# A change to a kernel

A Trainium2 kernel in raw Bass. Each change is traced through the code before it is run; then its result is given, and at the end why.

## The inputs

From the reference program:

~~~python
kernel_name = 'mk_decoder_postln_d1_seqx_r8_0cf0f8'
~~~

The reference program's inputs, by name, type and shape:

~~~text
x: float32 [4, 256, 256]
ctx_2048: float32 [4, 256, 256]
mask_Bx1xS2_ff0: float32 [4, 1, 256]
L0_attn_Wqkv: float32 [768, 256]
L0_attn_b_qkv: float32 [768]
L0_attn_Wout: float32 [256, 256]
L0_attn_b_out: float32 [256]
L0_ffn_w_fc: float32 [640, 256]
L0_ffn_w_proj: float32 [256, 640]
~~~

## The kernel

This version passes the check below. Parts that the changes do not touch are left out, as marked.

~~~python
from contextlib import ExitStack
import numpy as np
import concourse.bass as bass
from concourse import mybir
F32 = mybir.dt.float32
BF16 = mybir.dt.bfloat16
FP16 = mybir.dt.float16
I32 = mybir.dt.int32
ALU = mybir.AluOpType
ACT = mybir.ActivationFunctionType
AX = mybir.AxisListType
P = 128
B, S, D, H = 4, 256, 256, 16
HD = D // H
T = B * S
TB = T // P
DC = D // P
F = 640
FC = F // P
HALF = T // 2
HC = P // HD
PAIRS = H // 2
GROUPS = H // 4
PRODUCTS = [(0, 0), (0, 1), (1, 0), (1, 1), (0, 2), (2, 0)]
ROW_BIAS = HD * len(PRODUCTS)
ROW_MAX = ROW_BIAS + 3
ROWS = ROW_MAX + 3
TRI = P + 2 * P
MASKED = -1.0e9
LN_EPS = 1e-5
FP8_MAX = 448.0
FP8_EPS = 1e-12
EXPONENT = 0x7F800000
FP8_SMALLEST = 2.0 ** -6
H_SCALE = 0.25
BANK_SM, BANK_ST, BANK_O, BANK_Y = 0, 4, 6, 7
F1_BANKS = (6, 7, 0, 1)
P_SLOTS = 8
def decoder_kernel(nc, x_nat, x_tr, ctx_in, mask_in, w_qk, b_qk, w_v, b_v, w_out, b_out, w_fc, w_proj,
                   alibi, out):
    es = ExitStack()
    with es:
        def sb(name, shape, dt=F32):
            return es.enter_context(nc.sbuf_tensor(name, shape, dt))
        def sem(name):
            return es.enter_context(nc.semaphore(name))
        xT = sb("xT", [P, DC, T])
        x_res = sb("x_res", [P, TB, D])
# ... lines 49 to 54 left out
        wfc = sb("wfc", [P, DC, F])
        wpj = sb("wpj", [P, FC, D])
        wfc_t = sb("wfc_t", [P, DC, F], FP16)
        wpj_t = sb("wpj_t", [P, FC, D], FP16)
        w_low = sb("w_low", [P, FC * D], FP16)
        kv_ctx = sb("kv_ctx", [P, TB, D])
# ... lines 61 to 63 left out
        ident = sb("ident", [P, P], BF16)
        ident_f = sb("ident_f", [P, P])
        mask_qk = sb("mask_qk", [P, 2, P], BF16)
        mask_kq = sb("mask_kq", [P, 2, P], BF16)
# ... lines 68 to 70 left out
        stack_q = sb("stack_q", [P, B * H * S], BF16)
        stack_k = sb("stack_k", [P, B * H * S], BF16)
        v_nat = sb("v_nat", [P, TB, D])
        v_b = sb("v_b", [P, 2, H, 2 * HD])
        negm3 = sb("negm3", [P, H, 3])
        negm = sb("negm", [P, 2, H])
        negm_r = sb("negm_r", [P, 2, 2, H])
        negm_p = sb("negm_p", [P, 2, P // H, H], BF16)
        negm_T = sb("negm_T", [3 * H, S], BF16)
        pT = sb("pT", [P, P_SLOTS, TRI])
        o_raw = sb("o_raw", [P, GROUPS, S])
        rden = sb("rden", [P, 2, H])
# ... lines 83 to 91 left out
        sc = sb("sc", [P, 32])
# ... lines 93 to 111 left out
        magic = xT[:].rearrange("p c (a n) -> p (c a) n", n=D)
        xy = kv_ctx
        ps = es.enter_context(nc.psum_tensor("ps", [P, 8, 512], F32))
        ld = {n: sem("ld_" + n) for n in (
            "xT0", "xT1", "wqk", "bqk", "x", "wv", "bv", "bo", "wo", "wfc", "wpj", "ctx", "mask")}
        consts = sem("consts")
        pool_step = sem("pool_step")
        xres_done = sem("xres_done")
# ... lines 120 to 124 left out
        v_mm, v_done, vb_done = sem("v_mm"), sem("v_done"), sem("vb_done")
        smax_mm, smax_red, mparts, mT_mm, mT_done, mrows = (sem(n) for n in (
            "smax_mm", "smax_red", "mparts", "mT_mm", "mT_done", "mrows"))
        st_mm, exp_done, pv_mm, o_copied = sem("st_mm"), sem("exp_done"), sem("pv_mm"), sem("o_copied")
        ot_mm, rden_done, o_done, oT_mm, oT_done, y_mm, r1_done = (sem(n) for n in (
            "ot_mm", "rden_done", "o_done", "oT_mm", "oT_done", "y_mm", "r1_done"))
        stat_done, aggr_done = sem("stat_done"), sem("aggr_done")
# ... lines 132 to 137 left out
        kvq_done, tern_done, ctx_scaled, kv_scaled, kv_clipped, kv_magic = (sem(n) for n in (
            "kvq_done", "tern_done", "ctx_scaled", "kv_scaled", "kv_clipped", "kv_magic"))
# ... lines 140 to 145 left out
        stored = sem("stored")
        def wait(eng, s, value):
            if isinstance(value, int) and value <= 0:
                return
            eng.wait_ge(s, value)
        def cols(b, i, first, count):
            at = (b * H + i) * S + first
            return slice(at, at + count) if isinstance(b, int) else bass.ds(at, count)
        def blocks(b):
            return slice(2 * b, 2 * b + 2) if isinstance(b, int) else bass.ds(2 * b, 2)
        def block(b, i):
            return slice(2 * b + i, 2 * b + i + 1) if isinstance(b, int) else bass.ds(2 * b + i, 1)
        def diag(bank):
            return ps[:, bank, :].rearrange("p (a c) -> p a c", c=2 * P)[:, :, 0:P]
        units = [(half, j) for half in range(2) for j in range(4)]
        def unit_part(n, i):
            half, j = units[n]
            return parts[:, i, j // 2, 2 * half:2 * half + 2, (j % 2) * S:(j % 2 + 1) * S]
        def head(i):
            return HC * (i % 2) + i // 2
        blk_ctx = es.enter_context(nc.Block())
        @blk_ctx.sync
        def _(sp):
# ... lines 169 to 175 left out
            for b in range(B):
                for qk, stack in ((0, stack_q), (1, stack_k)):
                    sp.wait_ge(qk_p2, 4 * (b // 2) + 2 * qk + 2)
                    for g, pair in enumerate(PRODUCTS):
                        sp.dma_start(stack[HD * g:HD * (g + 1), cols(b, 0, 0, H * S)],
                                     parts[:, pair[qk], qk, b, :]).then_inc(stacked[b], 16)
            sp.dma_start(maskb[:], mask_in.rearrange("b a n -> (a b) n").partition_broadcast(P))\
                .then_inc(ld["mask"], 16)
            def max_rows(b):
                sp.wait_ge(mT_done, b + 1)
                sp.dma_start(stack_q[ROW_MAX:ROW_MAX + 3, cols(b, 0, 0, H * S)], negm_T[:]).then_inc(mrows, 16)
            for b in range(B):
                max_rows(b)
            out_v = out.rearrange("b (c p) n -> p (b c) n", p=P)
            for n in range(B):
                sp.wait_ge(y_done, 2 * n + 2)
                sp.dma_start(out_v[:, 2 * n:2 * n + 2, :], y_out[:, 2 * n:2 * n + 2, :]).then_inc(stored, 16)
            sp.wait_ge(stored, 16 * (TB // 2))
        @blk_ctx.gpsimd
        def _(pool):
            steps = [0]
            def step(ins):
                steps[0] += 1
                ins.then_inc(pool_step, 1)
                pool.wait_ge(pool_step, steps[0])
            nc.gpsimd.memset(ones_b[:], 1.0).then_inc(consts, 1)
            nc.gpsimd.memset(v_b[:], 1.0)
            nc.gpsimd.memset(expo[:], -0.5)
            nc.gpsimd.memset(negm_p[:], 0.0)
            nc.gpsimd.memset(ident_f[:], 0.0)
            nc.gpsimd.memset(mask_qk[:], 0.0)
            step(nc.gpsimd.memset(mask_kq[:], 0.0))
            nc.gpsimd.affine_select(out=ident_f[:], in_=ident_f[:], compare_op=ALU.not_equal, fill=1.0,
                                    base=0, pattern=[[-1, P]], channel_multiplier=1)
            nc.gpsimd.affine_select(out=mask_qk[:], in_=mask_qk[:], compare_op=ALU.is_ge, fill=MASKED,
                                    base=0, pattern=[[0, 2], [-1, P]], channel_multiplier=1)
            step(nc.gpsimd.affine_select(out=mask_kq[:], in_=mask_kq[:], compare_op=ALU.is_ge, fill=MASKED,
                                         base=0, pattern=[[0, 2], [1, P]], channel_multiplier=-1))
            nc.gpsimd.tensor_copy(ident[:], ident_f[:]).then_inc(consts, 1)
            for stack, row in ((stack_q, ROW_BIAS), (stack_k, ROW_MAX)):
                pool.dma_start(stack[row:row + 3, :].rearrange("p (a t) -> p a t", a=B * H // 4),
# ... lines 217 to 233 left out
            step(nc.gpsimd.tensor_tensor(out=sc[:, 23:24], in0=sc[:, 22:23], in1=sc[:, 15:16], op=ALU.mult))
            nc.gpsimd.tensor_scalar(sc[:, 24:25], sc[:, 23:24], H_SCALE ** -2, None, ALU.mult)\
                .then_inc(tern_done, 1)
            def ternarise(i):
                w2, wt2 = ((wfc, wfc_t), (wpj, wpj_t))[i]
                w2, wt2 = w2[:].rearrange("p a n -> p (a n)"), wt2[:].rearrange("p a n -> p (a n)")
                nc.gpsimd.tensor_scalar(w_low[:], w2, sc[:, 18 + i:19 + i], None, ALU.is_lt)
                step(nc.gpsimd.tensor_scalar(wt2, w2, sc[:, 16 + i:17 + i], None, ALU.is_gt))
                nc.gpsimd.tensor_tensor(out=wt2, in0=wt2, in1=w_low[:], op=ALU.subtract).then_inc(tern_done, 1)
            def copy_values(b):
                wait(pool, pv_mm, b * GROUPS)
                nc.gpsimd.tensor_copy(v_b[:, :, :, 0:HD],
                                      v_nat[:, blocks(b), :].rearrange("p k (h d) -> p k h d", h=H))\
                    .then_inc(vb_done, 1)
            def rstds(n):
                pool.wait_ge(aggr_done, 2 * n + 2)
                side = 0 if n < B else n % 2
                nc.gpsimd.tensor_scalar(ve[:, side, :], mv[:, side, :, 1], LN_EPS, None, ALU.add)\
                    .then_inc(ve_done, 1)
                pool.wait_ge(ve_done, n + 1)
                nc.gpsimd.tensor_tensor(out=rstd[:, side, :], in0=ve[:, side, :], in1=expo[:],
                                        op=ALU.pow).then_inc(rstd_done, 1)
            def add_mask(b):
                pool.wait_ge(x1_done, 2 * b + 2)
                nc.gpsimd.tensor_tensor(out=x1m[:, 2 * b:2 * b + 2, :], in0=x1[:, 2 * b:2 * b + 2, :],
                                        in1=maskb[:, b, :].unsqueeze(1).to_broadcast([P, 2, D]),
                                        op=ALU.add).then_inc(x1m_done, 1)
            pool.wait_ge(v_done, 4)
            copy_values(0)
            for n in range(B):
                pool.wait_ge(kv_scaled, n + 1)
                k2 = kv_ctx[:, 2 * n:2 * n + 2, :]
                nc.gpsimd.tensor_scalar(k2, k2, FP8_MAX, -FP8_MAX, ALU.min, ALU.max).then_inc(kv_clipped, 1)
            def round_context(n):
                pool.wait_ge(kv_magic, n + 1)
                k2, m2 = kv_ctx[:, 2 * n:2 * n + 2, :], magic[:, 2 * n:2 * n + 2, :]
                step(nc.gpsimd.tensor_tensor(out=k2, in0=k2, in1=m2, op=ALU.add))
                nc.gpsimd.tensor_tensor(out=kv_q[:, 2 * n:2 * n + 2, :], in0=k2, in1=m2, op=ALU.subtract)\
                    .then_inc(kvq_done, 1)
            ternarise(0)
            copy_values(1)
            round_context(0)
            round_context(1)
            pool.wait_ge(ld["mask"], 16)
            rstds(0)
            add_mask(0)
            copy_values(2)
            round_context(2)
            round_context(3)
            rstds(1)
            add_mask(1)
            copy_values(3)
            ternarise(1)
            rstds(2)
            add_mask(2)
            rstds(3)
            pool.wait_ge(x_max, 1)
            nc.gpsimd.partition_all_reduce(sc[:, 11:12], sc[:, 10:11], P, bass.bass_isa.ReduceOp.max)\
                .then_inc(x_all, 1)
            add_mask(3)
            for n in range(B, 3 * B):
                rstds(n)
        @blk_ctx.scalar
        def _(act):
            act.dma_start(bqk[:], b_qk).then_inc(ld["bqk"], 16)
            act.dma_start(wv[:], w_v.rearrange("(c p) n -> p c n", p=P)).then_inc(ld["wv"], 16)
            act.dma_start(bv[:], b_v.partition_broadcast(P)).then_inc(ld["bv"], 16)
# ... lines 301 to 313 left out
            def sum_weights(w, col):
                nc.scalar.activation(pT[:].rearrange("p a n -> p (a n)")[:, 0:FC * D],
                                     w[:].rearrange("p a n -> p (a n)"), ACT.Abs,
                                     accum_out=sc[:, col:col + 1]).then_inc(wsum, 1)
# ... lines 318 to 330 left out
            def exps(b, p):
                for i in (2 * p, 2 * p + 1):
                    act.wait_ge(st_mm, b * H + i + 1)
                    if i % 4 == 0:
                        wait(act, pv_mm, b * GROUPS + i // 4 - 1)
                    nc.scalar.activation(pT[:, i % P_SLOTS, :], ps[:, BANK_ST + i % 2, 0:TRI], ACT.Exp)\
                        .then_inc(exp_done, 1)
            def copy_o(b, i):
                act.wait_ge(pv_mm, b * GROUPS + 2 * i + 2)
                wait(act, ot_mm, b * 2)
                nc.scalar.activation(o_raw[:, 2 * i:2 * i + 2, :].rearrange("p g q -> p (g q)"),
                                     ps[:, BANK_O, :], ACT.Copy).then_inc(o_copied, 1)
            def copy_oT(b):
                act.wait_ge(oT_mm, b + 1)
                wait(act, y_mm, b)
                nc.scalar.activation(oT[:].rearrange("p c q -> p (c q)"), ps[:, BANK_Y, :], ACT.Copy)\
                    .then_inc(oT_done, 1)
            def copy_max(b):
                act.wait_ge(mT_mm, b + 1)
                wait(act, mrows, b * 16)
                nc.scalar.activation(negm_T[:], ps[0:3 * H, BANK_Y, 0:P].bitcast(BF16), ACT.Copy)\
                    .then_inc(mT_done, 1)
            def body(b, prev, nxt):
                for p in range(PAIRS):
                    exps(b, p)
                    if p == 0 and prev:
                        copy_o(b - 1, 1)
                    if p == 4 and prev:
                        copy_oT(b - 1)
                    if p == 5:
                        copy_o(b, 0)
                    if p == 6 and nxt:
                        copy_max(b + 1)
            copy_max(0)
            body(0, False, True)
            with act.Fori(1, B - 1) as b:
                body(b, True, True)
# ... lines 368 to 374 left out
            def x2_high(n):
                act.wait_ge(x2T_mm, n + 1)
                nc.scalar.activation(x2_hi[:, :, n * S:(n + 1) * S],
                                     ps[:, 4 + n % 2, :].rearrange("p (c t) -> p c t", c=DC), ACT.Copy)\
                    .then_inc(x2hi_done, 1)
# ... lines 380 to 396 left out
        def _(dve):
            v = nc.vector
            steps = [0]
            def step(ins):
                steps[0] += 1
                ins.then_inc(dve_step, 1)
                dve.wait_ge(dve_step, steps[0])
            dve.wait_ge(ld["bqk"], 16)
            v.tensor_scalar(bqk[:, 0:2], bqk[:, 0:2], HD ** -0.5, None, ALU.mult).then_inc(bq_done, 1)
            def qk_parts(n):
                t3, r3 = (a[:, n % 2, :].rearrange("p (b t) -> p b t", b=2) for a in (qk_t, qk_r))
                dve.wait_ge(qk_p0, n + 1)
                v.tensor_tensor(out=r3, in0=t3, in1=unit_part(n, 0), op=ALU.subtract).then_inc(qk_r1, 1)
                dve.wait_ge(qk_r1, n + 1)
                v.tensor_copy(unit_part(n, 1), r3).then_inc(qk_p1, 1)
                dve.wait_ge(qk_p1, n + 1)
                v.tensor_tensor(out=unit_part(n, 2), in0=r3, in1=unit_part(n, 1), op=ALU.subtract)\
                    .then_inc(qk_p2, 1)
# ... lines 415 to 422 left out
            def fp8_scale(amax, scale, inverse):
                step(v.tensor_scalar(sc[:, 20:21], amax, FP8_EPS, None, ALU.max))
                step(v.reciprocal(sc[:, 21:22], sc[:, 20:21]))
                v.tensor_scalar(inverse, sc[:, 20:21], 1.0 / FP8_MAX, None, ALU.mult)
                return v.tensor_scalar(scale, sc[:, 21:22], FP8_MAX, None, ALU.mult)
            def rounding(dst, y):
                step(v.tensor_scalar(dst.bitcast(I32), y.bitcast(I32), EXPONENT, None, ALU.bitwise_and))
                return v.tensor_scalar(dst, dst, FP8_SMALLEST, 1.5 * 2.0 ** 20, ALU.max, ALU.mult)
# ... lines 431 to 437 left out
            dve.wait_ge(ctx_all, 1)
            fp8_scale(sc[:, 1:2], sc[:, 8:9], sc[:, 9:10]).then_inc(ctx_scaled, 1)
            def row_max(b, p):
                dve.wait_ge(smax_mm, b * PAIRS + p + 1)
                if p == 0:
                    wait(dve, mparts, b * 7)
                bank = BANK_SM + 2 * (p % 2)
                v.tensor_reduce(negm3[:, 2 * p:2 * p + 2, :],
                                ps[:, bank:bank + 2, 0:TRI].rearrange("p e (a k) -> p e a k", k=P), AX.X, ALU.max,
                                negate=True).then_inc(smax_red, 1)
            def max_parts(b):
                dve.wait_ge(smax_red, (b + 1) * PAIRS)
                wait(dve, mT_mm, b)
                if isinstance(b, int) and b == 0:
                    dve.wait_ge(consts, 2)
                v.tensor_copy(negm[:, 0, :], negm3[:, :, 0]).then_inc(mparts, 1)
                v.tensor_tensor(out=negm[:, 1, :], in0=negm3[:, :, 1], in1=negm3[:, :, 2], op=ALU.min)\
                    .then_inc(mparts, 1)
                dve.wait_ge(mparts, b * 7 + 2)
                v.tensor_copy(negm_p[:, :, 0, :], negm[:]).then_inc(mparts, 1)
                dve.wait_ge(mparts, b * 7 + 3)
                v.tensor_tensor(out=negm_r[:, 0, :, :], in0=negm[:], in1=negm_p[:, :, 0, :], op=ALU.subtract)\
                    .then_inc(mparts, 1)
                dve.wait_ge(mparts, b * 7 + 4)
                v.tensor_copy(negm_p[:, :, 1, :], negm_r[:, 0, :, :]).then_inc(mparts, 1)
                dve.wait_ge(mparts, b * 7 + 5)
                v.tensor_tensor(out=negm_r[:, 1, :, :], in0=negm_r[:, 0, :, :], in1=negm_p[:, :, 1, :],
                                op=ALU.subtract).then_inc(mparts, 1)
                dve.wait_ge(mparts, b * 7 + 6)
                v.tensor_copy(negm_p[:, :, 2, :], negm_r[:, 1, :, :]).then_inc(mparts, 1)
            def normalise(b, i):
                dve.wait_ge(ot_mm, 2 * b + i + 1)
                wait(dve, oT_mm, b)
                heads = ps[:, BANK_Y, :].rearrange("p (h d) -> p h d", d=2 * HD)
                v.reciprocal(rden[:, i, :].unsqueeze(2), heads[:, :, HD:HD + 1]).then_inc(rden_done, 1)
                dve.wait_ge(rden_done, 2 * b + i + 1)
                for c in range(DC):
                    last = v.tensor_tensor(out=o_nrm[:, i, c * P:(c + 1) * P].rearrange("p (h d) -> p h d", d=HD),
                                           in0=heads[:, c:H:DC, 0:HD],
                                           in1=rden[:, i, c:H:DC].unsqueeze(2).to_broadcast([P, HC, HD]),
                                           op=ALU.mult)
                last.then_inc(o_done, 1)
            def add_residual(b):
                dve.wait_ge(y_mm, b + 1)
                if isinstance(b, int) and b == 0:
                    dve.wait_ge(xres_done, 1)
                v.tensor_tensor(out=r1[:, blocks(b), :], in0=ps[:, BANK_Y, :].rearrange("p (k n) -> p k n", k=2),
                                in1=x_res[:, blocks(b), :], op=ALU.add).then_inc(r1_done, 1)
                statistics(lambda i: r1[:, block(b, i), :], b, 0, r1_done, b + 1)
            def statistics(rows, n, parity, summed, count):
                dve.wait_ge(summed, 1)
                dve.wait_ge(summed, count)
                wait(dve, aggr_done, 2 * n)
                for i in range(2):
                    v.bn_stats(stats[:, i, :], rows(i)).then_inc(stat_done, 1)
                for i in range(2):
                    dve.wait_ge(stat_done, 1)
                    dve.wait_ge(stat_done, 2 * n + i + 1)
                    v.bn_aggr(mv[:, parity, i, :], stats[:, i, :]).then_inc(aggr_done, 1)
            def first_norm(b):
                dve.wait_ge(rstd_done, b + 1)
                for i in range(2):
                    v.tensor_scalar(x1[:, block(b, i), :], r1[:, block(b, i), :], mv[:, 0, i, 0:1],
                                    rstd[:, 0, i:i + 1], ALU.subtract, ALU.mult).then_inc(x1_done, 1)
                dve.wait_ge(x1_done, 2 * b + 2)
                v.tensor_reduce(amax[:, b:b + 1] if isinstance(b, int) else amax[:, bass.ds(b, 1)],
                                x1[:, blocks(b), :], AX.XY, ALU.max, apply_absolute_value=True).then_inc(b_max, 1)
            def body(b, prev, nxt):
                for p in range(PAIRS):
                    if nxt:
                        row_max(b + 1, p)
                    if prev and p in (2, 4):
                        normalise(b - 1, p // 2 - 1)
                if nxt:
                    max_parts(b + 1)
                if prev:
                    add_residual(b - 1)
                    first_norm(b - 1)
            for p in range(PAIRS):
                row_max(0, p)
                if p % 2 == 0:
                    qk_parts(4 + p // 2)
            max_parts(0)
            for n in range(B):
                dve.wait_ge(kv_clipped, n + 1)
                rounding(magic[:, 2 * n:2 * n + 2, :], kv_ctx[:, 2 * n:2 * n + 2, :]).then_inc(kv_magic, 1)
            body(0, False, True)
            with dve.Fori(1, B - 1) as b:
                body(b, True, True)
            body(B - 1, True, False)
            normalise(B - 1, 0)
# ... lines 529 to 537 left out
            def unit(a, n):
                return a[:, 2 * n:2 * n + 2, :].rearrange("p a n -> p (a n)")
# ... lines 540 to 546 left out
            def turned(n):
                dve.wait_ge(xqT_mm, n + 1)
                v.tensor_scalar(x_qT[:, :, n * S:(n + 1) * S],
                                ps[:, n % 2, 0:S].bitcast(BF16).rearrange("p (c t) -> p c t", c=DC),
                                -FP8_MAX, None, ALU.max).then_inc(xqT_done, 1)
# ... lines 552 to 563 left out
            def x2_low(n):
                dve.wait_ge(x2hi_done, n + 1)
                v.tensor_tensor(out=x2_lo[:, :, n * S:(n + 1) * S],
                                in0=ps[:, 4 + n % 2, :].rearrange("p (c t) -> p c t", c=DC),
                                in1=x2_hi[:, :, n * S:(n + 1) * S], op=ALU.subtract).then_inc(x2lo_done, 1)
# ... lines 569 to 579 left out
            def last_residual(n):
                dve.wait_ge(f2_mm, n + 1)
                v.scalar_tensor_tensor(unit(r1, n), ps[:, 2 + n, :], sc[:, 24:25], unit(x2, n),
                                       ALU.mult, ALU.add).then_inc(r3_done, 1)
                statistics(lambda i: r1[:, 2 * n + i, :], 2 * B + n, (2 * B + n) % 2, r3_done, n + 1)
# ... lines 585 to 607 left out
        def _(pe):
            mm = nc.tensor.matmul
            pe.wait_ge(ld["wqk"], 16)
            def project_qk(n):
                half, j = units[n]
                if j == 0:
                    pe.wait_ge(ld[f"xT{half}"], 16)
                wait(pe, qk_f32, n - 3)
                for c in range(DC):
                    last = mm(ps[:, 4 + n % 4, :], wqk[:, c, j, :], xT[:, c, half * HALF:(half + 1) * HALF],
                              start=(c == 0), stop=(c == DC - 1))
                last.then_inc(qk_mm, 1)
# ... lines 620 to 630 left out
            def score_max(b, p):
                wait(pe, smax_red, b * PAIRS + p - 1)
                for e in range(2):
                    i, bank = 2 * p + e, BANK_SM + 2 * (p % 2) + e
                    mm(diag(bank), ident[:], mask_qk[:], start=True, stop=False, skip_group_check=True)
                    mm(ps[:, bank, 0:P], stack_q[0:ROW_MAX, cols(b, i, 0, P)], stack_k[0:ROW_MAX, cols(b, i, 0, P)],
                       start=False, stop=False, skip_group_check=True)
                    last = mm(ps[:, bank, P:TRI], stack_q[0:ROW_MAX, cols(b, i, P, P)],
                              stack_k[0:ROW_MAX, cols(b, i, 0, S)], start=False, stop=True, skip_group_check=True)
                last.then_inc(smax_mm, 1)
            def scores(b, p):
                if p == 0:
                    pe.wait_ge(mrows, (b + 1) * 16)
                for i in (2 * p, 2 * p + 1):
                    wait(pe, exp_done, b * H + i - 1)
                    bank = BANK_ST + i % 2
                    mm(diag(bank), ident[:], mask_kq[:], start=True, stop=False, skip_group_check=True)
                    mm(ps[:, bank, 0:S], stack_k[0:ROWS, cols(b, i, 0, P)], stack_q[0:ROWS, cols(b, i, 0, S)],
                       start=False, stop=False, skip_group_check=True)
                    mm(ps[:, bank, S:TRI], stack_k[0:ROWS, cols(b, i, P, P)], stack_q[0:ROWS, cols(b, i, P, P)],
                       start=False, stop=True, skip_group_check=True).then_inc(st_mm, 1)
            def max_to_rows(b):
                pe.wait_ge(mparts, (b + 1) * 7)
                wait(pe, r1_done, b - 1)
                for i in range(2):
                    last = nc.tensor.transpose(ps[:, BANK_Y, i * P // 2:(i + 1) * P // 2].bitcast(BF16),
                                               negm_p[:, i, :, :].rearrange("p a h -> p (a h)"), ident[:])
                last.then_inc(mT_mm, 1)
            def values(b, g):
                pe.wait_ge(exp_done, b * H + 4 * g + 4)
                if g == 0:
                    pe.wait_ge(vb_done, b + 1)
                if g % 2 == 0:
                    wait(pe, o_copied, 2 * b + g // 2)
                o = (g % 2) * S
                for k in range(2):
                    for j in range(4):
                        prob = pT[:, (4 * g + j) % P_SLOTS, :]
                        last = mm(ps[32 * j:32 * j + 32, BANK_O, o + k * P:o + S], v_b[:, k, head(4 * g + j), :],
                                  prob[:, 0:S] if k == 0 else prob[:, S:TRI], start=(k == 0), stop=(k == 1),
                                  skip_group_check=True)
                last.then_inc(pv_mm, 1)
            def queries_down(b, i):
                if i == 0:
                    pe.wait_ge(o_copied, 2 * b + 2)
                    if isinstance(b, int) and b == B - 1:
                        pe.wait_ge(r1_done, b)
                    else:
                        pe.wait_ge(mT_done, b + 2)
                else:
                    pe.wait_ge(o_done, 2 * b + 1)
                for g in range(GROUPS):
                    last = nc.tensor.transpose(ps[:, BANK_Y, g * P:(g + 1) * P],
                                               o_raw[:, g, i * P:(i + 1) * P], ident_f[:])
                last.then_inc(ot_mm, 1)
            def features_down(b):
                pe.wait_ge(o_done, 2 * b + 2)
                for i in range(2):
                    for c in range(DC):
                        last = nc.tensor.transpose(ps[:, BANK_Y, c * S + i * P:c * S + (i + 1) * P],
                                                   o_nrm[:, i, c * P:(c + 1) * P], ident_f[:])
                last.then_inc(oT_mm, 1)
            def project(b):
                pe.wait_ge(oT_done, b + 1)
                for i in range(2):
                    for c in range(DC):
                        last = mm(ps[:, BANK_Y, i * D:(i + 1) * D], oT[:, c, i * P:(i + 1) * P], wo[:, c, :],
                                  start=(c == 0), stop=(c == DC - 1))
                last.then_inc(y_mm, 1)
            def body(b, prev, nxt):
                for p in range(PAIRS):
                    scores(b, p)
                    if p == 0 and prev:
                        values(b - 1, 3)
                    if p == 3:
                        values(b, 0)
                    if p == 4 and prev:
                        project(b - 1)
                    if p == 5:
                        values(b, 1)
                    if p == 5 and nxt:
                        max_to_rows(b + 1)
                    if p == 7:
                        values(b, 2)
                    for q in (2 * p, 2 * p + 1):
                        if nxt and q < PAIRS:
                            score_max(b + 1, q)
                        if prev and q in (2, 4):
                            queries_down(b - 1, q // 2 - 1)
                        if prev and q == 6:
                            features_down(b - 1)
            pe.wait_ge(consts, 2)
            pe.wait_ge(stacked[0], 12 * 16)
            pe.wait_ge(stack_const, 3 * 16)
            pe.wait_ge(v_done, 4)
            for p in range(PAIRS):
                score_max(0, p)
                if p % 2 == 0:
                    project_qk(4 + p // 2)
            pe.wait_ge(qk_f32, 8)
            max_to_rows(0)
            pe.wait_ge(stacked[1], 12 * 16)
            pe.wait_ge(ld["wo"], 16)
            body(0, False, True)
# ... lines 735 to 809 left out
def kernel(x, ctx_2048, mask_Bx1xS2_ff0, L0_attn_Wqkv, L0_attn_b_qkv, L0_attn_Wout, L0_attn_b_out,
# ... lines 811 to 815 left out
    x, ctx, mask, wqkv, bqkv, wout, bout, wfc, wproj = (_np.asarray(a) for a in (
        x, ctx_2048, mask_Bx1xS2_ff0, L0_attn_Wqkv, L0_attn_b_qkv, L0_attn_Wout, L0_attn_b_out,
        L0_ffn_w_fc, L0_ffn_w_proj))
# ... lines 819 to 824 left out
    for part in range(3):
# ... lines 826 to 834 left out
    args = [nc.dram_tensor(n, a.shape, _mybir.dt.from_np(a.dtype), kind="ExternalInput").ap()
            for n, a in arrays.items()]
    y = nc.dram_tensor("y", (B, S, D), F32, kind="ExternalOutput").ap()
# ... lines 838 to 841 left out
~~~

## The check

Each version is built for the chip and then run in the instruction-level simulator with its race detector on. The run must end, and the outputs must be finite and agree with the reference within bounds. A version can fail by a data race, a semaphore race, a deadlock, NaN or inf, wrong values, a read of memory that it has not written, or a refusal by the build. The simulator fills memory that was never written with NaN and refuses most reads of bytes that still belong to an earlier tile.

## Change 1, to the kernel above

~~~diff
--- before.py
+++ after.py
@@ -71,12 +71,11 @@
         stack_q = sb("stack_q", [P, B * H * S], BF16)
         stack_k = sb("stack_k", [P, B * H * S], BF16)
         v_nat = sb("v_nat", [P, TB, D])
-        v_b = sb("v_b", [P, 2, H, 2 * HD])
+        v_ones = sb("v_ones", [P, 2, H, 2 * HD])
         negm3 = sb("negm3", [P, H, 3])
-        negm = sb("negm", [P, 2, H])
-        negm_r = sb("negm_r", [P, 2, 2, H])
-        negm_p = sb("negm_p", [P, 2, P // H, H], BF16)
-        negm_T = sb("negm_T", [3 * H, S], BF16)
+        negm_r = sb("negm_r", [P, 2, 2, HC])
+        negm_p = sb("negm_p", [P, 2, 2, P // HC, HC], BF16)
+        negm_T = sb("negm_T", [3 * HC, 2, S], BF16)
         pT = sb("pT", [P, P_SLOTS, TRI])
         o_raw = sb("o_raw", [P, GROUPS, S])
         rden = sb("rden", [P, 2, H])
@@ -125,7 +124,8 @@
         v_mm, v_done, vb_done = sem("v_mm"), sem("v_done"), sem("vb_done")
         smax_mm, smax_red, mparts, mT_mm, mT_done, mrows = (sem(n) for n in (
             "smax_mm", "smax_red", "mparts", "mT_mm", "mT_done", "mrows"))
-        st_mm, exp_done, pv_mm, o_copied = sem("st_mm"), sem("exp_done"), sem("pv_mm"), sem("o_copied")
+        st_mm, exp_done, pv_mm, o_copied = (sem(n) for n in (
+            "st_mm", "exp_done", "pv_mm", "o_copied"))
         ot_mm, rden_done, o_done, oT_mm, oT_done, y_mm, r1_done = (sem(n) for n in (
             "ot_mm", "rden_done", "o_done", "oT_mm", "oT_done", "y_mm", "r1_done"))
         stat_done, aggr_done = sem("stat_done"), sem("aggr_done")
@@ -148,6 +148,13 @@
             if isinstance(value, int) and value <= 0:
                 return
             eng.wait_ge(s, value)
+        def wait_apart(eng, s, value):
+            if isinstance(value, int):
+                eng.wait_ge(s, value)
+            else:
+                value = eng.snap(eng.to_reg(value))
+                eng.wait_ge(s, 1)
+                eng.wait_ge(s, value)
         def cols(b, i, first, count):
             at = (b * H + i) * S + first
             return slice(at, at + count) if isinstance(b, int) else bass.ds(at, count)
@@ -181,11 +188,6 @@
                                      parts[:, pair[qk], qk, b, :]).then_inc(stacked[b], 16)
             sp.dma_start(maskb[:], mask_in.rearrange("b a n -> (a b) n").partition_broadcast(P))\
                 .then_inc(ld["mask"], 16)
-            def max_rows(b):
-                sp.wait_ge(mT_done, b + 1)
-                sp.dma_start(stack_q[ROW_MAX:ROW_MAX + 3, cols(b, 0, 0, H * S)], negm_T[:]).then_inc(mrows, 16)
-            for b in range(B):
-                max_rows(b)
             out_v = out.rearrange("b (c p) n -> p (b c) n", p=P)
             for n in range(B):
                 sp.wait_ge(y_done, 2 * n + 2)
@@ -199,18 +201,18 @@
                 ins.then_inc(pool_step, 1)
                 pool.wait_ge(pool_step, steps[0])
             nc.gpsimd.memset(ones_b[:], 1.0).then_inc(consts, 1)
-            nc.gpsimd.memset(v_b[:], 1.0)
+            nc.gpsimd.memset(v_ones[:], 1.0).then_inc(consts, 1)
             nc.gpsimd.memset(expo[:], -0.5)
             nc.gpsimd.memset(negm_p[:], 0.0)
-            nc.gpsimd.memset(ident_f[:], 0.0)
             nc.gpsimd.memset(mask_qk[:], 0.0)
-            step(nc.gpsimd.memset(mask_kq[:], 0.0))
-            nc.gpsimd.affine_select(out=ident_f[:], in_=ident_f[:], compare_op=ALU.not_equal, fill=1.0,
-                                    base=0, pattern=[[-1, P]], channel_multiplier=1)
+            nc.gpsimd.memset(mask_kq[:], 0.0)
+            step(nc.gpsimd.memset(ident_f[:], 0.0))
             nc.gpsimd.affine_select(out=mask_qk[:], in_=mask_qk[:], compare_op=ALU.is_ge, fill=MASKED,
                                     base=0, pattern=[[0, 2], [-1, P]], channel_multiplier=1)
-            step(nc.gpsimd.affine_select(out=mask_kq[:], in_=mask_kq[:], compare_op=ALU.is_ge, fill=MASKED,
-                                         base=0, pattern=[[0, 2], [1, P]], channel_multiplier=-1))
+            nc.gpsimd.affine_select(out=mask_kq[:], in_=mask_kq[:], compare_op=ALU.is_ge, fill=MASKED,
+                                    base=0, pattern=[[0, 2], [1, P]], channel_multiplier=-1)
+            step(nc.gpsimd.affine_select(out=ident_f[:], in_=ident_f[:], compare_op=ALU.not_equal, fill=1.0,
+                                         base=0, pattern=[[-1, P]], channel_multiplier=1))
             nc.gpsimd.tensor_copy(ident[:], ident_f[:]).then_inc(consts, 1)
             for stack, row in ((stack_q, ROW_BIAS), (stack_k, ROW_MAX)):
                 pool.dma_start(stack[row:row + 3, :].rearrange("p (a t) -> p a t", a=B * H // 4),
@@ -234,20 +236,9 @@
             step(nc.gpsimd.tensor_tensor(out=sc[:, 23:24], in0=sc[:, 22:23], in1=sc[:, 15:16], op=ALU.mult))
             nc.gpsimd.tensor_scalar(sc[:, 24:25], sc[:, 23:24], H_SCALE ** -2, None, ALU.mult)\
                 .then_inc(tern_done, 1)
-            def ternarise(i):
-                w2, wt2 = ((wfc, wfc_t), (wpj, wpj_t))[i]
-                w2, wt2 = w2[:].rearrange("p a n -> p (a n)"), wt2[:].rearrange("p a n -> p (a n)")
-                nc.gpsimd.tensor_scalar(w_low[:], w2, sc[:, 18 + i:19 + i], None, ALU.is_lt)
-                step(nc.gpsimd.tensor_scalar(wt2, w2, sc[:, 16 + i:17 + i], None, ALU.is_gt))
-                nc.gpsimd.tensor_tensor(out=wt2, in0=wt2, in1=w_low[:], op=ALU.subtract).then_inc(tern_done, 1)
-            def copy_values(b):
-                wait(pool, pv_mm, b * GROUPS)
-                nc.gpsimd.tensor_copy(v_b[:, :, :, 0:HD],
-                                      v_nat[:, blocks(b), :].rearrange("p k (h d) -> p k h d", h=H))\
-                    .then_inc(vb_done, 1)
             def rstds(n):
-                pool.wait_ge(aggr_done, 2 * n + 2)
-                side = 0 if n < B else n % 2
+                wait_apart(pool, aggr_done, 2 * n + 2)
+                side = n % 2 if isinstance(n, int) and n >= B else 0
                 nc.gpsimd.tensor_scalar(ve[:, side, :], mv[:, side, :, 1], LN_EPS, None, ALU.add)\
                     .then_inc(ve_done, 1)
                 pool.wait_ge(ve_done, n + 1)
@@ -258,8 +249,6 @@
                 nc.gpsimd.tensor_tensor(out=x1m[:, 2 * b:2 * b + 2, :], in0=x1[:, 2 * b:2 * b + 2, :],
                                         in1=maskb[:, b, :].unsqueeze(1).to_broadcast([P, 2, D]),
                                         op=ALU.add).then_inc(x1m_done, 1)
-            pool.wait_ge(v_done, 4)
-            copy_values(0)
             for n in range(B):
                 pool.wait_ge(kv_scaled, n + 1)
                 k2 = kv_ctx[:, 2 * n:2 * n + 2, :]
@@ -270,27 +259,24 @@
                 step(nc.gpsimd.tensor_tensor(out=k2, in0=k2, in1=m2, op=ALU.add))
                 nc.gpsimd.tensor_tensor(out=kv_q[:, 2 * n:2 * n + 2, :], in0=k2, in1=m2, op=ALU.subtract)\
                     .then_inc(kvq_done, 1)
-            ternarise(0)
-            copy_values(1)
-            round_context(0)
-            round_context(1)
+            def body(b, prev, nxt):
+                for p in range(PAIRS):
+                    if not nxt and p % 2 == 1:
+                        round_context(p // 2)
+                if prev:
+                    rstds(b - 1)
+            body(0, False, True)
+            with pool.Fori(1, B - 1) as b:
+                body(b, True, True)
+            body(B - 1, True, False)
             pool.wait_ge(ld["mask"], 16)
-            rstds(0)
-            add_mask(0)
-            copy_values(2)
-            round_context(2)
-            round_context(3)
-            rstds(1)
-            add_mask(1)
-            copy_values(3)
-            ternarise(1)
-            rstds(2)
-            add_mask(2)
-            rstds(3)
+            for n in range(B - 1):
+                add_mask(n)
+            rstds(B - 1)
             pool.wait_ge(x_max, 1)
             nc.gpsimd.partition_all_reduce(sc[:, 11:12], sc[:, 10:11], P, bass.bass_isa.ReduceOp.max)\
                 .then_inc(x_all, 1)
-            add_mask(3)
+            add_mask(B - 1)
             for n in range(B, 3 * B):
                 rstds(n)
         @blk_ctx.scalar
@@ -345,23 +331,44 @@
                 wait(act, y_mm, b)
                 nc.scalar.activation(oT[:].rearrange("p c q -> p (c q)"), ps[:, BANK_Y, :], ACT.Copy)\
                     .then_inc(oT_done, 1)
-            def copy_max(b):
-                act.wait_ge(mT_mm, b + 1)
-                wait(act, mrows, b * 16)
-                nc.scalar.activation(negm_T[:], ps[0:3 * H, BANK_Y, 0:P].bitcast(BF16), ACT.Copy)\
+            def copy_max(b, half):
+                act.wait_ge(mT_mm, 2 * b + half + 1)
+                wait(act, mrows, 16 * (2 * b + half - 1))
+                nc.scalar.activation(negm_T[:, half, :], ps[0:3 * HC, BANK_Y, 0:P].bitcast(BF16), ACT.Copy)\
                     .then_inc(mT_done, 1)
+            def send_max(b, half):
+                act.wait_ge(mT_done, 2 * b + half + 1)
+                act.dma_start(stack_q[ROW_MAX:ROW_MAX + 3, cols(b, HC * half, 0, HC * S)], negm_T[:, half, :])\
+                    .then_inc(mrows, 16)
+            def copy_values(b):
+                wait(act, pv_mm, b * GROUPS)
+                nc.scalar.activation(v_ones[:, :, :, 0:HD],
+                                     v_nat[:, blocks(b), :].rearrange("p k (h d) -> p k h d", h=H), ACT.Copy)\
+                    .then_inc(vb_done, 1)
             def body(b, prev, nxt):
                 for p in range(PAIRS):
                     exps(b, p)
-                    if p == 0 and prev:
-                        copy_o(b - 1, 1)
-                    if p == 4 and prev:
-                        copy_oT(b - 1)
-                    if p == 5:
+                    if p == 2:
+                        copy_values(b)
+                    if p == 0:
+                        copy_max(b, 1)
+                        if prev:
+                            copy_o(b - 1, 1)
+                    if p == 1:
+                        send_max(b, 1)
+                    if p == 4:
                         copy_o(b, 0)
-                    if p == 6 and nxt:
-                        copy_max(b + 1)
-            copy_max(0)
+                    if p == 5 and nxt:
+                        copy_max(b + 1, 0)
+                    if p == 6:
+                        if nxt:
+                            send_max(b + 1, 0)
+                        if prev:
+                            copy_oT(b - 1)
+            copy_max(0, 0)
+            send_max(0, 0)
+            act.wait_ge(v_done, 4)
+            act.wait_ge(consts, 2)
             body(0, False, True)
             with act.Fori(1, B - 1) as b:
                 body(b, True, True)
@@ -439,36 +446,38 @@
             fp8_scale(sc[:, 1:2], sc[:, 8:9], sc[:, 9:10]).then_inc(ctx_scaled, 1)
             def row_max(b, p):
                 dve.wait_ge(smax_mm, b * PAIRS + p + 1)
-                if p == 0:
-                    wait(dve, mparts, b * 7)
+                if p % 4 == 0:
+                    wait(dve, mparts, 6 * (2 * b + p // 4))
                 bank = BANK_SM + 2 * (p % 2)
                 v.tensor_reduce(negm3[:, 2 * p:2 * p + 2, :],
                                 ps[:, bank:bank + 2, 0:TRI].rearrange("p e (a k) -> p e a k", k=P), AX.X, ALU.max,
                                 negate=True).then_inc(smax_red, 1)
-            def max_parts(b):
-                dve.wait_ge(smax_red, (b + 1) * PAIRS)
-                wait(dve, mT_mm, b)
-                if isinstance(b, int) and b == 0:
-                    dve.wait_ge(consts, 2)
-                v.tensor_copy(negm[:, 0, :], negm3[:, :, 0]).then_inc(mparts, 1)
-                v.tensor_tensor(out=negm[:, 1, :], in0=negm3[:, :, 1], in1=negm3[:, :, 2], op=ALU.min)\
+            def max_parts(b, half):
+                done = 6 * (2 * b + half)
+                dve.wait_ge(smax_red, b * PAIRS + 4 * half + 4)
+                wait(dve, mT_mm, 2 * b + half - 1)
+                if isinstance(b, int) and b == 0 and half == 0:
+                    dve.wait_ge(consts, 3)
+                three = negm3[:, HC * half:HC * (half + 1), :]
+                negm, (r0, r1_), (p0, p1, p2) = (three[:, :, 0:2].rearrange("p h k -> p k h"),
+                                                 (negm_r[:, 0], negm_r[:, 1]),
+                                                 (negm_p[:, half, :, part, :] for part in range(3)))
+                v.tensor_tensor(out=three[:, :, 1], in0=three[:, :, 1], in1=three[:, :, 2], op=ALU.min)\
                     .then_inc(mparts, 1)
-                dve.wait_ge(mparts, b * 7 + 2)
-                v.tensor_copy(negm_p[:, :, 0, :], negm[:]).then_inc(mparts, 1)
-                dve.wait_ge(mparts, b * 7 + 3)
-                v.tensor_tensor(out=negm_r[:, 0, :, :], in0=negm[:], in1=negm_p[:, :, 0, :], op=ALU.subtract)\
-                    .then_inc(mparts, 1)
-                dve.wait_ge(mparts, b * 7 + 4)
-                v.tensor_copy(negm_p[:, :, 1, :], negm_r[:, 0, :, :]).then_inc(mparts, 1)
-                dve.wait_ge(mparts, b * 7 + 5)
-                v.tensor_tensor(out=negm_r[:, 1, :, :], in0=negm_r[:, 0, :, :], in1=negm_p[:, :, 1, :],
-                                op=ALU.subtract).then_inc(mparts, 1)
-                dve.wait_ge(mparts, b * 7 + 6)
-                v.tensor_copy(negm_p[:, :, 2, :], negm_r[:, 1, :, :]).then_inc(mparts, 1)
-            def normalise(b, i):
+                dve.wait_ge(mparts, done + 1)
+                v.tensor_copy(p0, negm).then_inc(mparts, 1)
+                dve.wait_ge(mparts, done + 2)
+                v.tensor_tensor(out=r0, in0=negm, in1=p0, op=ALU.subtract).then_inc(mparts, 1)
+                dve.wait_ge(mparts, done + 3)
+                v.tensor_copy(p1, r0).then_inc(mparts, 1)
+                dve.wait_ge(mparts, done + 4)
+                v.tensor_tensor(out=r1_, in0=r0, in1=p1, op=ALU.subtract).then_inc(mparts, 1)
+                dve.wait_ge(mparts, done + 5)
+                v.tensor_copy(p2, r1_).then_inc(mparts, 1)
+            def normalise(b, i, bank=BANK_Y):
                 dve.wait_ge(ot_mm, 2 * b + i + 1)
                 wait(dve, oT_mm, b)
-                heads = ps[:, BANK_Y, :].rearrange("p (h d) -> p h d", d=2 * HD)
+                heads = ps[:, bank, :].rearrange("p (h d) -> p h d", d=2 * HD)
                 v.reciprocal(rden[:, i, :].unsqueeze(2), heads[:, :, HD:HD + 1]).then_inc(rden_done, 1)
                 dve.wait_ge(rden_done, 2 * b + i + 1)
                 for c in range(DC):
@@ -479,20 +488,16 @@
                 last.then_inc(o_done, 1)
             def add_residual(b):
                 dve.wait_ge(y_mm, b + 1)
-                if isinstance(b, int) and b == 0:
-                    dve.wait_ge(xres_done, 1)
                 v.tensor_tensor(out=r1[:, blocks(b), :], in0=ps[:, BANK_Y, :].rearrange("p (k n) -> p k n", k=2),
                                 in1=x_res[:, blocks(b), :], op=ALU.add).then_inc(r1_done, 1)
                 statistics(lambda i: r1[:, block(b, i), :], b, 0, r1_done, b + 1)
             def statistics(rows, n, parity, summed, count):
-                dve.wait_ge(summed, 1)
-                dve.wait_ge(summed, count)
+                wait_apart(dve, summed, count)
                 wait(dve, aggr_done, 2 * n)
                 for i in range(2):
                     v.bn_stats(stats[:, i, :], rows(i)).then_inc(stat_done, 1)
                 for i in range(2):
-                    dve.wait_ge(stat_done, 1)
-                    dve.wait_ge(stat_done, 2 * n + i + 1)
+                    wait_apart(dve, stat_done, 2 * n + i + 1)
                     v.bn_aggr(mv[:, parity, i, :], stats[:, i, :]).then_inc(aggr_done, 1)
             def first_norm(b):
                 dve.wait_ge(rstd_done, b + 1)
@@ -502,26 +507,46 @@
                 dve.wait_ge(x1_done, 2 * b + 2)
                 v.tensor_reduce(amax[:, b:b + 1] if isinstance(b, int) else amax[:, bass.ds(b, 1)],
                                 x1[:, blocks(b), :], AX.XY, ALU.max, apply_absolute_value=True).then_inc(b_max, 1)
+            def ternarise(i):
+                w2, wt2 = ((wfc, wfc_t), (wpj, wpj_t))[i]
+                w2, wt2 = w2[:].rearrange("p a n -> p (a n)"), wt2[:].rearrange("p a n -> p (a n)")
+                dve.wait_ge(tern_done, 1 + i)
+                step(v.tensor_scalar(w_low[:], w2, sc[:, 18 + i:19 + i], None, ALU.is_lt))
+                v.scalar_tensor_tensor(wt2, w2, sc[:, 16 + i:17 + i], w_low[:], ALU.is_gt, ALU.subtract)\
+                    .then_inc(tern_done, 1)
+            def context_magic():
+                for n in range(B):
+                    dve.wait_ge(kv_clipped, n + 1)
+                    rounding(magic[:, 2 * n:2 * n + 2, :], kv_ctx[:, 2 * n:2 * n + 2, :]).then_inc(kv_magic, 1)
             def body(b, prev, nxt):
                 for p in range(PAIRS):
                     if nxt:
                         row_max(b + 1, p)
-                    if prev and p in (2, 4):
-                        normalise(b - 1, p // 2 - 1)
-                if nxt:
-                    max_parts(b + 1)
+                        if p == 3:
+                            max_parts(b + 1, 0)
+                    elif p == 0:
+                        context_magic()
+                    elif p == 4:
+                        ternarise(0)
+                    elif p == 6:
+                        ternarise(1)
+                    if prev and p in (2, 3):
+                        normalise(b - 1, p - 2)
                 if prev:
                     add_residual(b - 1)
+                if nxt:
+                    max_parts(b + 1, 1)
+                if prev:
                     first_norm(b - 1)
             for p in range(PAIRS):
                 row_max(0, p)
+                if p == 3:
+                    max_parts(0, 0)
                 if p % 2 == 0:
                     qk_parts(4 + p // 2)
-            max_parts(0)
-            for n in range(B):
-                dve.wait_ge(kv_clipped, n + 1)
-                rounding(magic[:, 2 * n:2 * n + 2, :], kv_ctx[:, 2 * n:2 * n + 2, :]).then_inc(kv_magic, 1)
+            max_parts(0, 1)
             body(0, False, True)
+            dve.wait_ge(xres_done, 1)
             with dve.Fori(1, B - 1) as b:
                 body(b, True, True)
             body(B - 1, True, False)
@@ -639,8 +664,8 @@
                               stack_k[0:ROW_MAX, cols(b, i, 0, S)], start=False, stop=True, skip_group_check=True)
                 last.then_inc(smax_mm, 1)
             def scores(b, p):
-                if p == 0:
-                    pe.wait_ge(mrows, (b + 1) * 16)
+                if p % 4 == 0:
+                    pe.wait_ge(mrows, 16 * (2 * b + p // 4 + 1))
                 for i in (2 * p, 2 * p + 1):
                     wait(pe, exp_done, b * H + i - 1)
                     bank = BANK_ST + i % 2
@@ -649,12 +674,17 @@
                        start=False, stop=False, skip_group_check=True)
                     mm(ps[:, bank, S:TRI], stack_k[0:ROWS, cols(b, i, P, P)], stack_q[0:ROWS, cols(b, i, P, P)],
                        start=False, stop=True, skip_group_check=True).then_inc(st_mm, 1)
-            def max_to_rows(b):
-                pe.wait_ge(mparts, (b + 1) * 7)
-                wait(pe, r1_done, b - 1)
+            def max_to_rows(b, half):
+                pe.wait_ge(mparts, 6 * (2 * b + half + 1))
+                if half == 0 and not (isinstance(b, int) and b <= 1):
+                    pe.wait_ge(o_done, 2 * b - 2)
+                elif half == 0 and b == 1:
+                    pe.wait_ge(mT_done, 2)
+                elif isinstance(b, int) and b == 0 and half == 1:
+                    pe.wait_ge(mT_done, 1)
                 for i in range(2):
                     last = nc.tensor.transpose(ps[:, BANK_Y, i * P // 2:(i + 1) * P // 2].bitcast(BF16),
-                                               negm_p[:, i, :, :].rearrange("p a h -> p (a h)"), ident[:])
+                                               negm_p[:, half, i, :, :].rearrange("p a h -> p (a h)"), ident[:])
                 last.then_inc(mT_mm, 1)
             def values(b, g):
                 pe.wait_ge(exp_done, b * H + 4 * g + 4)
@@ -666,7 +696,8 @@
                 for k in range(2):
                     for j in range(4):
                         prob = pT[:, (4 * g + j) % P_SLOTS, :]
-                        last = mm(ps[32 * j:32 * j + 32, BANK_O, o + k * P:o + S], v_b[:, k, head(4 * g + j), :],
+                        last = mm(ps[32 * j:32 * j + 32, BANK_O, o + k * P:o + S],
+                                  v_ones[:, k, head(4 * g + j), :],
                                   prob[:, 0:S] if k == 0 else prob[:, S:TRI], start=(k == 0), stop=(k == 1),
                                   skip_group_check=True)
                 last.then_inc(pv_mm, 1)
@@ -676,7 +707,7 @@
                     if isinstance(b, int) and b == B - 1:
                         pe.wait_ge(r1_done, b)
                     else:
-                        pe.wait_ge(mT_done, b + 2)
+                        pe.wait_ge(mT_done, 2 * b + 4)
                 else:
                     pe.wait_ge(o_done, 2 * b + 1)
                 for g in range(GROUPS):
@@ -685,6 +716,8 @@
                 last.then_inc(ot_mm, 1)
             def features_down(b):
                 pe.wait_ge(o_done, 2 * b + 2)
+                if not (isinstance(b, int) and b >= B - 2):
+                    pe.wait_ge(mT_done, 2 * b + 5)
                 for i in range(2):
                     for c in range(DC):
                         last = nc.tensor.transpose(ps[:, BANK_Y, c * S + i * P:c * S + (i + 1) * P],
@@ -700,26 +733,23 @@
             def body(b, prev, nxt):
                 for p in range(PAIRS):
                     scores(b, p)
+                    if p == 0:
+                        max_to_rows(b, 1)
                     if p == 0 and prev:
                         values(b - 1, 3)
-                    if p == 3:
-                        values(b, 0)
-                    if p == 4 and prev:
+                    if p in (2, 4, 6):
+                        values(b, p // 2 - 1)
+                    if p == 6 and prev:
+                        features_down(b - 1)
+                    if p == 7 and prev:
                         project(b - 1)
-                    if p == 5:
-                        values(b, 1)
-                    if p == 5 and nxt:
-                        max_to_rows(b + 1)
-                    if p == 7:
-                        values(b, 2)
-                    for q in (2 * p, 2 * p + 1):
-                        if nxt and q < PAIRS:
-                            score_max(b + 1, q)
-                        if prev and q in (2, 4):
-                            queries_down(b - 1, q // 2 - 1)
-                        if prev and q == 6:
-                            features_down(b - 1)
-            pe.wait_ge(consts, 2)
+                    if nxt:
+                        score_max(b + 1, p)
+                    if p in (1, 2) and prev:
+                        queries_down(b - 1, p - 1)
+                    if p == 4 and nxt:
+                        max_to_rows(b + 1, 0)
+            pe.wait_ge(consts, 3)
             pe.wait_ge(stacked[0], 12 * 16)
             pe.wait_ge(stack_const, 3 * 16)
             pe.wait_ge(v_done, 4)
@@ -728,7 +758,7 @@
                 if p % 2 == 0:
                     project_qk(4 + p // 2)
             pe.wait_ge(qk_f32, 8)
-            max_to_rows(0)
+            max_to_rows(0, 0)
             pe.wait_ge(stacked[1], 12 * 16)
             pe.wait_ge(ld["wo"], 16)
             body(0, False, True)
~~~

### Trace

1. Hunks in order:
   - Buffers: `v_b` becomes `v_ones`. `negm` goes. `negm_r`, `negm_p` and `negm_T` are recut into halves of HC = 8 heads.
   - `wait_apart` is added. SP loses `max_rows`. The Pool constants are reordered, and `consts` now reaches 3.
   - Pool loses `ternarise` and `copy_values`, and gains a Fori `body` with `rstds` and `round_context`. `add_mask` moves later.
   - ACT gains half-wise `copy_max`, `send_max` (DMA) and `copy_values`. `copy_oT` moves to p = 6 and `copy_o(b, 0)` to p = 4.
   - DVE gets half-wise `max_parts`, `ternarise`, `context_magic`, and a moved `xres_done` wait.
   - PE gets half-wise `max_to_rows` and a new order of BANK_Y and BANK_O users.

2. Space and shapes.
   - Per partition `negm` loses 128 B and `negm_r` loses 128 B. `negm_p` grows from 512 to 1024 B and `negm_T` from 512 to 1024 B. The net is +768 B; some allocations are left out, so no total can be formed.
   - `negm_p[:, half, i, :, :]` is 16*8 = 128 columns with row index part*8 + head. `ps[0:3 * HC, BANK_Y, 0:P]` as BF16 is [24, 256].
   - The DMA moves 24*256 = 6144 elements to 3 rows of 8*256 columns, row = part. Head 8*half + h lands at `cols(b, HC * half, ...)`. The layout is the same as before, per half.

3. Constants. Does ACT write `v_ones` before the ones arrive?
   - `ones_b` makes `consts` 1, the `v_ones` memset makes 2, and `ident` makes 3 only after two `step` waits. ACT's `act.wait_ge(consts, 2)` therefore needs the memset.
   - PE and the first `max_parts` wait for 3, behind the masks, `negm_p` and `ident`. Columns HD and up of `v_ones` keep 1.0. Closed.

4. `max_parts` arithmetic.
   - There are six increments: min 1, p0 2, r0 3, p1 4, r1_ 5, p2 6. Waits `done + 1` to `done + 5` precede each reader.
   - The in-place `three[:, :, 1]` min matches the old second row, and `"p h k -> p k h"` gives [P, 2, 8].
   - Reuse of `negm3`: `row_max(1, 0)` waits for 12 and `row_max(0, 4)` for 6, both issued earlier on DVE.
   - Reuse of `negm_p`: `(b, half)` waits `mT_mm` 2b+half-1, the transpose of the same half one batch earlier. `negm_r` is reused after the next half's `done + 2` wait. All hold.

5. BANK_Y, the crowded bank. Trips:
   - Prologue: `max_to_rows(0, 0)` follows `qk_f32` 8, so the projection banks are drained.
   - Body 0: `max_to_rows(0, 1)` waits `mT_done` 1; at p = 4 `max_to_rows(1, 0)` waits `mT_done` 2.
   - Body 1, p = 0: `max_to_rows(1, 1)` has no `mT_done` wait. Could it overwrite the unread (1, 0)? `scores(1, 0)` comes first and waits `mrows` 48, which includes `send_max(1, 0)`, issued after `mT_done` 3. The read is done.
   - Body 1, p = 1: `queries_down(0, 0)` waits `mT_done` 4. At p = 2, `queries_down(0, 1)` waits `o_done` 1. At p = 4 `max_to_rows(2, 0)` waits `o_done` 2. At p = 6 `features_down(0)` waits `mT_done` 5, which is `copy_max(2, 0)`. At p = 7 `project(0)` waits `oT_done` 1.
   - Body 2, p = 0: `max_to_rows(2, 1)` overwrites the projection. Does it follow the residual read? It waits `mparts` 36. DVE issues `add_residual(0)` first, whose `statistics` waits `r1_done`, and only then `max_parts(2, 1)`. The order reaches PE through `mparts`.
   - Body 3: `queries_down(2, 0)` needs `mT_done` 8, the total of 2*4. `features_down(2)` has no later maximum to wait for. Nothing in this bank is left unordered in these trips.

6. `mrows`: can two DMAs share it in flight?
   - `send_max(b, 1)` follows `exps(b, 1)`, hence `scores(b, 0)`, hence `mrows` 16(2b+1). `send_max(b+1, 0)` follows `exps(b, 6)`, hence `scores(b, 4)` and 16(2b+2). Only one is ever outstanding.
   - The Trainium skill warns that two DMAs in flight on one semaphore can satisfy a wait early; that situation does not arise.
   - `copy_max(b, half)` waits 16(2b+half-1), the last sender of its `negm_T` half.

7. `v_ones`, `pT` and BANK_O.
   - `copy_values(b)` waits `pv_mm` 4b, so `values(b-1, 3)` (PE p = 0) has finished. `values(b, 0)` at p = 2 waits `vb_done` b+1.
   - `exps` i = 8 needs `pv_mm` 4b+1 (PE p = 2); i = 12 needs 4b+2 (PE p = 4).
   - `values(b, 2)` needs `o_copied` 2b+1, from ACT p = 4, which needs `ot_mm` 2b, from PE p = 2. All of these point backwards.

8. Cycle hunt in a middle trip, b = 1.
   - DVE p = 2 normalises after `queries_down(0, 0)` (PE p = 1). PE p = 2 issues `score_max(2, 2)` before `queries_down(0, 1)`, so `row_max(2, 2)` and then `normalise` can run.
   - PE p = 4 needs `max_parts(2, 0)` and `normalise(0, 1)`, both DVE p = 3, which need only PE up to p = 3.
   - ACT p = 5 `copy_max(2, 0)` needs PE p = 4. PE p = 6 `features_down(0)` needs ACT p = 5. ACT p = 6 `copy_oT(0)` needs PE p = 6. PE p = 7 needs ACT p = 6, and `scores(1, 7)` needs only `exps(1, 6)`, issued before that copy.
   - DVE then does `add_residual(0)`, whose `aggr_done` 2 frees Pool `rstds(0)`, and `first_norm(0)` waits `rstd_done` 1. No cycle.

9. Moved Pool work.
   - Pool body(B-1) runs `round_context(0..3)`, waiting `kv_magic` from DVE `context_magic` at p = 0 of its last body, which waits `kv_clipped`, issued before Pool's bodies. Its `step` counts lie outside every Fori.
   - `add_mask(0..2)` waits up to `x1_done` 6, after `rstds(2)`; then `rstds(3)`, `x_max`, `add_mask(3)`. The consumers are partly left out, so they are not judged.
   - `rstds` in the loop uses side 0. `mv` and `rstd` reuse is held by `first_norm`'s `rstd_done` and `x1_done` waits before the next `bn_aggr`.

10. `ternarise` on DVE.
   - Pool makes `tern_done` 1; `ternarise(0)` waits 1 and makes 2; `ternarise(1)` waits 2 and makes 3. The total is unchanged, and `w_low` is rewritten only after its reader finished.
   - `(w2 is_gt s) - w_low` gives 1, 0 or -1 in FP16 as before. Both inputs are SBUF tensors starting at partition 0, within the Trainium skill's rule on quadrants.
   - The writers of `sc[:, 16:20]` are left out.

11. `xres_done` is now waited before the Fori. The old wait needed an integer b of 0, which the looped call never gave, so this one is stricter. Its increment is left out. No printed line makes that increment depend on body 1.

12. `wait_apart` waits 1 and then the value for a register, and the value alone for an integer; the threshold is the same. The ACT DMA with a register column offset keeps the partition in dim 0 and has contiguous rows.

13. No fault follows from the printed lines. The riskiest new access is `max_to_rows(b, 1)` overwriting BANK_Y without a direct `r1_done` or `mT_done` wait in the looped trips. It is closed by `pe.wait_ge(mrows, 16 * (2 * b + p // 4 + 1))` in `scores` and by `add_residual` standing before `max_parts(b + 1, 1)` on DVE. The remaining doubt is in the left-out tails and the register handling. The forecast is a pass.

Verdict before the run: it passes the check (chance of passing: 82 in 100).

### Result

The version passed the check.

## Why change 1 passed

A near version failed with a data race:

~~~text
RaceCondition: Single-core race (core 0)
READ(x_res) without proper synchronization with prior op WRITE(x_res) which is Pool instruction #23, but this READ is only synchronized with Pool instructions through #21.
Prior Instruction I-152 :  PL TensorTensor wait:S[ld_bo]>=16 out=[dt.float32@x_res_set:[[2048, 128], [1, 2048]]] in=[dt.float32@x_res_set:[[2048, 128], [1, 2048]], dt.float32@bo_set:[[256, 128], [0, 8], [1, 256]]] op=AluOpType.add  update:S[xres_done]++1
[cut]
~~~

From that version to this one:

~~~diff
--- before.py
+++ after.py
@@ -489,6 +489,4 @@
             def add_residual(b):
                 dve.wait_ge(y_mm, b + 1)
-                if isinstance(b, int) and b == 0:
-                    dve.wait_ge(xres_done, 1)
                 v.tensor_tensor(out=r1[:, blocks(b), :], in0=ps[:, BANK_Y, :].rearrange("p (k n) -> p k n", k=2),
                                 in1=x_res[:, blocks(b), :], op=ALU.add).then_inc(r1_done, 1)
@@ -513,4 +511,5 @@
                 w2, wt2 = ((wfc, wfc_t), (wpj, wpj_t))[i]
                 w2, wt2 = w2[:].rearrange("p a n -> p (a n)"), wt2[:].rearrange("p a n -> p (a n)")
+                dve.wait_ge(tern_done, 1 + i)
                 step(v.tensor_scalar(w_low[:], w2, sc[:, 18 + i:19 + i], None, ALU.is_lt))
                 v.scalar_tensor_tensor(wt2, w2, sc[:, 16 + i:17 + i], w_low[:], ALU.is_gt, ALU.subtract)\
@@ -528,6 +527,4 @@
                     elif p == 0:
                         context_magic()
-                    elif p == 3:
-                        dve.wait_ge(tern_done, 1)
                     elif p == 4:
                         ternarise(0)
@@ -550,4 +547,5 @@
             max_parts(0, 1)
             body(0, False, True)
+            dve.wait_ge(xres_done, 1)
             with dve.Fori(1, B - 1) as b:
                 body(b, True, True)
~~~

The easiest place to break is the first read of `x_res` by DVE, in `add_residual(0)`. The change moves `copy_values` from Pool to ACT. In the old kernel, Pool's `vb_done` reached DVE through PE's `values` and `project`, then `y_mm`. Pool raised it after its write of `x_res`, which ordered the write; so did DVE's own `kv_clipped` waits, which stood before `body(0, False, True)`. The printed guard `isinstance(b, int) and b == 0` protected nothing: `add_residual` gets a register from `body(b, True, True)` and the integer 2 from `body(B - 1, True, False)`, and in no printed call the integer 0.

With `vb_done` now raised by ACT, and DVE's `kv_clipped` waits moved into `context_magic` in its last body, nothing else carries Pool's progress that far. The near version kept the dead guard, and its message shows the read left uncovered: the READ of `x_res` is synchronized with Pool "only ... through #21", while the writer is #23, I-152, which updates `S[xres_done]++1`.

The passing version deletes the guard and issues `dve.wait_ge(xres_done, 1)` after `body(0, False, True)` and before the Fori, ahead of every `add_residual`. DVE therefore always takes the wait. The deciding rule, from the code and the message, is that a wait under `if isinstance(b, int) and b == 0` is not emitted when b is a loop register, and a read needs a wait that covers its writer.

On a chip. No chip run of this version is shown, and a pass in the simulator leaves that open.

The trace in hindsight. The forecast was right. Step 11 decided the point on which the near version failed: the old guard "needed an integer b of 0, which the looped call never gave", and the hoisted wait is always issued. It did not see why the dead guard used to be harmless: the Pool `vb_done` chain that `copy_values` took away, and the `kv_clipped` waits before `body(0, False, True)` that moved into `context_magic`. Step 13 ranked the BANK_Y overwrite in `max_to_rows(b, 1)` as riskiest instead; that order was sound.

Steps 9, 10 and 11 leaned on left-out lines: the `add_mask` consumers, the writers of `sc[:, 16:20]`, and the increment of `xres_done`, which the message now prints. The pass settles those doubts for the simulator.

To carry over. When work that raises a semaphore moves to another engine, list which earlier writes of the old engine that semaphore also ordered. Check too that any explicit wait meant to cover them is really emitted, since a guard on an integer index is dead when the call passes a loop register.
